# A change to a kernel

A Trainium2 kernel in raw Bass. Each change is traced through the code before it is run; then its result is given, and at the end why.

## The inputs

From the reference program:

~~~python
kernel_name = 'mk_macaron_d1_jaxref_r8_06f719'
~~~

The reference program's inputs, by name, type and shape:

~~~text
L0_attn_x: float32 [16, 256, 128]
L0_attn_Wq: float32 [128, 128]
L0_attn_Wk: float32 [32, 128]
L0_attn_Wv: float32 [32, 128]
L0_attn_Wg: float32 [32, 128]
L0_attn_Wo: float32 [128, 128]
L0_attn_q_gain: float32 [16]
L0_attn_lambda_param: float32 [16]
L0_ffn_gate_w: float32 [128, 8]
L0_ffn_w_gate: float32 [8, 128, 256]
L0_ffn_w_up: float32 [8, 128, 256]
L0_ffn_w_down: float32 [8, 256, 128]
L0_ffn_ws_gate: float32 [128, 256]
L0_ffn_ws_up: float32 [128, 256]
L0_ffn_ws_down: float32 [256, 128]
~~~

## The kernel

This version passes the check below. Parts that the changes do not touch are left out, as marked.

~~~python
from contextlib import ExitStack
import concourse.bass as bass
from concourse import mybir
F32 = mybir.dt.float32
F32R = mybir.dt.float32r
BF16 = mybir.dt.bfloat16
ALU = mybir.AluOpType
ACT = mybir.ActivationFunctionType
AX = mybir.AxisListType
P = 128
BATCH, SEQ, DIM = 16, 256, 128
TOKT = BATCH * SEQ // P
TILE = 512
SUB = TILE // P
NT = BATCH * SEQ // TILE
E, HID = 8, 256
NCH = (E + 1) * 2
LEAD = 4
HEADS, KVH, HD = 16, 4, 8
HALF = HD // 2
REP = HEADS // KVH
QKV = DIM + 3 * KVH * HD
NH = HEADS + KVH
GRP = 32
LN_EPS = 1e-5
RMS_EPS = 1.1920928955078125e-07
NEG = -1.0e30
UNITS = 24
T_LAG = 4
SLOTS = UNITS + T_LAG
class Links:
    def __init__(self, engine, sem):
        self.engine, self.sem, self.base, self.n = engine, sem, 0, 0
    def done(self, ins, apart=None):
        self.n += 1
        ins.then_inc(self.sem, 1)
        if apart:
            wait_apart(self.engine, self.sem, self.base + self.n, apart)
        else:
            self.engine.wait_ge(self.sem, self.base + self.n)
    def enter(self, i, per):
        self.start, self.per = self.base + self.n, per
        self.base, self.n = self.start + i * per, 0
    def leave(self, times):
        assert self.n == self.per, f"{self.n} steps in the body, not {self.per}"
        self.base, self.n = self.start + times * self.per, 0
def wait_apart(engine, sem, value, passed):
    engine.wait_ge(sem, value)
    engine.sem_inc(passed, 1)
def macaron(nc, x_in, w_gate, w_up, w_down, ws_gate, ws_up, ws_down, gate_w, wqkv, wo, q_gain, lam, rot, out):
    ctx = ExitStack()
    with ctx:
        def sb(name, shape, dt=F32):
            return ctx.enter_context(nc.sbuf_tensor(name, shape, dt))
        def sem(name):
            return ctx.enter_context(nc.semaphore(name))
        bank = [ctx.enter_context(nc.psum_tensor(f"bank{i}", [P, 512], F32)) for i in range(8)]
        g_ps, u_ps, y_ps, xw_ps, prep_ps, fin_ps = bank[0:2], bank[2:4], bank[4], bank[5], bank[6], bank[7]
        s_ps, t_ps, o_ps, a_ps, qT_ps, e_ps = bank[0:2], bank[2:4], bank[4], bank[5], bank[6], bank[7]
        x_sb = sb("x_sb", [P, TOKT, DIM])
        w_raw = sb("w_raw", [P, E + 1, 3, HID])
        w_hi = sb("w_hi", [P, E + 1, 3, HID], F32R)
        w_lo = sb("w_lo", [P, E + 1, 3, HID], F32R)
        pr = w_raw[:].rearrange("p e j d -> p (e j d)")[:, 0:6144].rearrange("p (a j n) -> p a j n", a=2, j=6)
        arena = sb("arena", [P, 7168], F32R)
        def cut(at, *dims):
            size = 1
            for d in dims:
                size *= d
            names_ = "abcd"[:len(dims)]
            flat = arena[:, at:at + size]
            return flat.rearrange(f"p ({' '.join(names_)}) -> p {' '.join(names_)}", **dict(zip(names_, dims)))
# ... lines 73 to 80 left out
        before = sb("before", [P, E, E])
        after = sb("after", [P, E, E])
# ... lines 83 to 140 left out
        S = {n: sem(n) for n in names}
# ... lines 142 to 148 left out
        GROUPS = [[E], [0], [1, 2], [3, 4], [5, 6, 7]]
        w_loaded = [sem(f"w_loaded{n}") for n in range(len(GROUPS))]
        ORDER = [E] + list(range(E))
        x_tok = x_in.rearrange("b (j p) d -> p (b j) d", p=P)
        out_tok = out.rearrange("b (j p) d -> p (b j) d", p=P)
        N_CONST = 4
        N_ATT = 5
        N_SMALL = 5
        SPLIT_AT = {6: [0], 9: [1], NCH: [2], NCH + 1: [3], NCH + 2: [4], NCH + 3: [5, 6, 7, 8]}
        def expert_lo(m):
            return m + 2
        block = ctx.enter_context(nc.Block())
        def nothing(*a):
            pass
        def ffn_stage(stage, step, prep, finish, tail, links=None, per=0, early=nothing):
            t0 = stage * NT
            def tile(t, par, last):
                for n in range(LEAD, NCH):
                    step(t, n, par, False, last)
                    if not last:
                        prep(t + 1, 1 - par, n)
                if not last:
                    for n in range(LEAD):
                        step(t + 1, n, 1 - par, False, False)
                    finish(t, par, last)
                else:
                    tail(t, par)
                    finish(t, par, last)
            for n in range(LEAD, NCH):
                prep(t0, 0, n)
                early(n)
            for n in range(LEAD):
                step(t0, n, 0, True, False)
                early(NCH + n)
            with (links[0].engine if links else engine_of[0]).Fori(0, NT // 2 - 1) as i:
                if links:
                    for li in links:
                        li.enter(i, per)
                tile(t0 + 2 * i, 0, False)
                tile(t0 + 2 * i + 1, 1, False)
            if links:
                for li in links:
                    li.leave(NT // 2 - 1)
            tile(t0 + NT - 2, 0, False)
            tile(t0 + NT - 1, 1, True)
        engine_of = [None]
        def attention(piece, per=0, links=None):
            def step(b, p, scores=True, late=True, tail=True, ahead=True):
                for slot in range(SLOTS):
                    piece(b, p, slot, scores, late, tail, ahead)
            def first():
                for slot in range(SLOTS):
                    piece(-1, 1, slot, False, False, False, True)
            first()
            step(0, 0, late=False, tail=False)
            step(1, 1, tail=False)
            loops = (BATCH - 4) // 2
            with (links[0].engine if links else engine_of[0]).Fori(0, loops) as i:
                if links:
                    for li in links:
                        li.enter(i, per)
                step(2 + 2 * i, 0)
                step(3 + 2 * i, 1)
            if links:
                for li in links:
                    li.leave(loops)
            step(BATCH - 2, 0)
            step(BATCH - 1, 1, ahead=False)
            step(BATCH, 0, scores=False, ahead=False)
            step(BATCH + 1, 1, scores=False, late=False, ahead=False)
        def normed_at(b, slot, first, usual, ahead):
            if isinstance(b, int) and b == -1 and slot == first:
                return True
            return ahead and slot == usual and not (isinstance(b, int) and b == BATCH - 2)
        COMBOS = [(0, 0, True), (1, 0, False), (1, 1, True)]
        S_UNITS = [(half, rep, c) for half in range(2) for rep in range(REP) for c in range(3)]
        S_SLOT = {slot: n for n, slot in enumerate(x for x in range(SLOTS) if x not in (8, 16, 18, 22))}
        @block.sync
        def _(sp):
            sp.dma_start(x_sb[:, 0:SUB, :], x_tok[:, 0:SUB, :]).then_inc(x_loaded, 16)
            for n, group in enumerate(GROUPS):
                e, k = group[0], len(group)
                gates, ups = (ws_gate, ws_up) if e == E else (w_gate[e:e + k], w_up[e:e + k])
                for j, part in enumerate((gates, ups)):
                    src = part if e == E else part.rearrange("e p h -> p e h")
                    dst = w_raw[:, e, j, :] if e == E else w_raw[:, e:e + k, j, :]
                    sp.dma_start(dst, src).then_inc(w_loaded[n], 16)
                for e in group:
                    down = ws_down if e == E else w_down[e]
                    sp.dma_start(w_raw[:, e, 2, :].rearrange("p (c h) -> p c h", c=2),
                                 down.rearrange("(c p) h -> p c h", p=P)).then_inc(w_loaded[n], 16)
            with sp.Fori(1, NT) as t:
                wait_apart(sp, x_loaded, t * 16, passed)
                sp.dma_start(x_sb[:, bass.ds(t * SUB, SUB), :], x_tok[:, bass.ds(t * SUB, SUB), :]).then_inc(x_loaded, 16)
            with sp.Fori(0, NT) as t:
                sp.wait_ge(xnew_done, t + NT + 1)
                sp.dma_start(out_tok[:, bass.ds(t * SUB, SUB), :], x_sb[:, bass.ds(t * SUB, SUB), :]).then_inc(x_stored, 16)
            sp.wait_ge(x_stored, 16 * NT)
        @block.gpsimd
        def _(pool):
# ... lines 249 to 255 left out
            def early(n):
                if n == 4:
                    self_.done(g.memset(before[:], 1.0))
                    self_.done(g.memset(after[:], 1.0))
                    g.affine_select(out=before[:], in_=before[:], compare_op=ALU.is_gt, fill=0.0, base=0,
                                    pattern=[[1, E], [-1, E]], channel_multiplier=0).then_inc(consts, 1)
                    g.affine_select(out=after[:], in_=after[:], compare_op=ALU.is_gt, fill=0.0, base=0,
                                    pattern=[[-1, E], [1, E]], channel_multiplier=0).then_inc(consts, 1)
                    pool.dma_start(wa_raw[:, 0:QKV], wqkv).then_inc(small_loaded, 16)
                    pool.dma_start(wa_raw[:, QKV:], wo).then_inc(small_loaded, 16)
                    pool.dma_start(rot_sb[:], rot.rearrange("(j p) a d -> p j a d", p=P)).then_inc(small_loaded, 16)
                    pool.dma_start(gain_in[:], q_gain.rearrange("(a h) -> a h", a=1).broadcast_to((P, HEADS))).then_inc(small_loaded, 16)
                    pool.dma_start(lam_in[:], lam.rearrange("(a h) -> a h", a=1).broadcast_to((P, HEADS))).then_inc(small_loaded, 16)
                if n == NCH + LEAD - 1:
                    self_.done(g.memset(ident_b[:], 0.0))
                    self_.done(g.memset(mask_b[:], 0.0))
                    g.affine_select(out=ident_b[:], in_=ident_b[:], compare_op=ALU.not_equal, fill=1.0, base=0,
                                    pattern=[[-1, P]], channel_multiplier=1).then_inc(att_consts, 1)
                    g.affine_select(out=mask_b[:], in_=mask_b[:], compare_op=ALU.is_ge, fill=NEG, base=0,
                                    pattern=[[0, KVH], [-1, P]], channel_multiplier=1).then_inc(att_consts, 1)
                    self_.done(g.memset(qs[:].bitcast(F32), 0.0))
                    self_.done(g.memset(ks[:].bitcast(F32), 0.0))
                    self_.done(g.memset(v1[:], 0.0))
                    g.memset(ks[:, :, :, :, 12:14].bitcast(F32), 1.0)
                    g.memset(v1[:, :, :, :, :, HALF:HALF + 1], 1.0)
                    g.memset(eps_col[:], RMS_EPS)
                    g.memset(kb[:].bitcast(F32), 0.0).then_inc(att_consts, 1)
                    pool.wait_ge(small_loaded, 16 * N_SMALL)
                    g.tensor_copy(cc[:, :, 0:HALF], rot_sb[:, :, 0, :])
                    g.tensor_copy(cc[:, :, HALF:HD], rot_sb[:, :, 0, :])
                    g.tensor_copy(ss[:, :, 0:HALF], rot_sb[:, :, 1, :])
                    g.tensor_scalar(ss[:, :, HALF:HD], rot_sb[:, :, 1, :], -1.0, None, ALU.mult)
                    self_.done(g.memset(gain[:], 1.0))
                    for j in range(2):
                        ins = g.tensor_copy(gain[:, j, 0:HEADS], gain_in[:])
                    ins.then_inc(att_consts, 1)
                    for rep in range(REP):
                        for j in range(2):
                            ins = g.tensor_copy(lam_x[:, rep, j, :, :],
                                                lam_in[:].rearrange("p (r i) -> p r i", i=REP)[:, :, rep:rep + 1]
                                                .broadcast_to((P, KVH, HALF)))
                    ins.then_inc(att_consts, 1)
            def power(t):
                wait_apart(pool, stats_done, t + 1, passed)
                self_.done(g.tensor_scalar(rstd[:], mv[:, :, 1], LN_EPS, 1.0, ALU.add, ALU.mult))
                g.tensor_tensor(rstd[:], rstd[:], minus_half[:, 0:SUB], ALU.pow).then_inc(rstd_done, 1)
            def scale(t, par, k):
                pool.wait_ge(wtok_done, t + 1)
                wait_apart(pool, xwT_done, t * E + k - 2, passed)
                for j in range(SUB):
                    ins = g.tensor_scalar(xw[:, k % 2, j, :], xn[:, par, j, :], w_tok[:, par, j, k - 1:k], 1.0,
                                          ALU.mult, ALU.mult)
                ins.then_inc(xw_done, 1)
            def scale_first(t, par, k):
                wait_apart(pool, wtok_done, t + 1, passed)
                for j in range(SUB):
                    ins = g.tensor_scalar(xw[:, k % 2, j, :], xn[:, par, j, :], w_tok[:, par, j, k - 1:k], 1.0,
                                          ALU.mult, ALU.mult)
                ins.then_inc(xw_done, 1)
            def step(t, n, par, first, last):
                if n % 2 == 0 and 3 <= n // 2 + 2 <= E:
                    scale(t, par, n // 2 + 2)
            def prep_at(stage):
                def prep(t, par, n):
                    if n == 4:
                        power(t)
                    if n == 17:
                        for k in (1, 2):
                            (scale_first if isinstance(t, int) and t == 0 else scale)(t, par, k)
                return prep
            def piece(b, p, slot, scores, late, tail, ahead):
                if normed_at(b, slot, 2, 24, ahead):
                    wait_apart(pool, a_stats, b + 2 + (slot == 24), passed)
                    self_.done(g.tensor_scalar(arstd[:], amv[:, :, 1], LN_EPS, 1.0, ALU.add, ALU.mult))
                    g.tensor_tensor(arstd[:], arstd[:], minus_half[:, 0:2], ALU.pow).then_inc(a_rstd, 1)
                if ahead and slot == 11:
                    wait_apart(pool, a_r0, b + 2, passed)
                    self_.done(g.tensor_scalar(ma[:], ms[:], 1.0 / HD, RMS_EPS, ALU.mult, ALU.add))
                    self_.done(g.tensor_tensor(ma[:], ma[:], r0[:], ALU.mult))
                    self_.done(g.tensor_tensor(ma[:], ma[:], r0[:], ALU.mult), apart=passed)
                    self_.done(g.tensor_scalar(ma[:], ma[:], -0.5, 1.5, ALU.mult, ALU.add))
                    self_.done(g.tensor_tensor(ma[:], ma[:], r0[:], ALU.mult))
                    g.tensor_tensor(rq[:], ma[:], gain[:], ALU.mult).then_inc(a_rq, 1)
                u = slot - T_LAG
                if late and u >= 0:
                    hp, j = u // 6, u % 6
                    wait_apart(pool, exp_done, (b - 1) * UNITS + u + 1, passed)
                    if j < 4:
                        v = pr[:, hp % 2, j, :].rearrange("p (i q) -> p i q", i=2)[:, :, 0:P]
                        pat = [[0, 2], [1, P]]
                    else:
                        v = pr[:, hp % 2, j, :].rearrange("p (i q) -> p i q", i=4)
                        pat = [[0, 4], [1, P]]
                    g.affine_select(out=v, in_=v, compare_op=ALU.is_ge, fill=0.0, base=0,
                                    pattern=pat, channel_multiplier=-1).then_inc(sel_done, 1)
            engine_of[0] = pool
            ffn_stage(0, step, prep_at(0), nothing, nothing, [self_], 2, early)
            pool.wait_ge(att_consts, N_ATT)
            attention(piece, 2 * 6, [self_])
            ffn_stage(1, step, prep_at(1), nothing, nothing, [self_], 2)
        @block.scalar
        def _(act):
            s = nc.scalar
            self_ = Links(act, act_self)
            engine_of[0] = act
            def expert_hi(m):
                n = [ORDER[m] in group for group in GROUPS].index(True)
                act.wait_ge(w_loaded[n], 16 * (2 + len(GROUPS[n])))
                s.copy(w_hi[:, ORDER[m]], w_raw[:, ORDER[m]]).then_inc(w_hi_done, 1)
            def early(n):
                if n == 5:
                    act.wait_ge(gw_loaded, 16)
                    s.copy(gw_hi[:], gw_raw[:]).then_inc(w_hi_done, 1)
                if n in SPLIT_AT:
                    for m in SPLIT_AT[n]:
                        expert_hi(m)
                if n == NCH + LEAD - 1:
                    act.wait_ge(small_loaded, 16 * N_SMALL)
                    s.copy(wa_hi[:], wa_raw[:]).then_inc(w_hi_done, 1)
            def step(t, n, par, first, last):
                c = t * NCH + n
                act.wait_ge(g_done, c + 1)
                if not (isinstance(t, int) and t == 0 and n < 2):
                    act.wait_ge(hid_done, c - 1)
                s.activation(act_g[:, n % 2, :], g_ps[n % 2][:], ACT.Silu).then_inc(silu_done, 1)
                if not (first and n == 0):
                    top(t, n - 1)
                if n % 2 == 0 and n // 2 + 1 <= E:
                    k = n // 2 + 1
                    act.wait_ge(xwT_done, t * E + k)
                    if not (isinstance(t, int) and t == 0 and k < 3):
                        act.wait_ge(u_done, c - 2 if k > 2 else c - 1)
                    s.copy(xw_hi[:, k % 2, :], xw_ps[:]).then_inc(xwhi_done, 1)
                if n == 1 and not first:
                    output(t - 1)
            def top(t, n):
                m = t * NCH + n
                act.wait_ge(hid_done, m + 1)
                if not (isinstance(t, int) and t == 0 and n < 3):
                    act.wait_ge(down_done, m - 2)
                s.copy(h_hi[:, n % 3, :], hid[:, n % 2, :]).then_inc(hhi_done, 1)
            def output(t):
                act.wait_ge(down_done, (t + 1) * NCH)
                s.activation(y_sb[:], y_ps[:], ACT.Copy, scale=0.5).then_inc(y_done, 1)
            def prep(t, par, n):
                if n == 7:
                    act.wait_ge(xnT_done, t + 1)
                    s.copy(x_hi[:, par, :], prep_ps[:]).then_inc(xhi_done, 1)
                if n == 10:
                    act.wait_ge(lsub_done, t + 1)
                    s.activation(th[:], lsub[:], ACT.Tanh, scale=0.5).then_inc(tanh_done, 1)
            def tail(t, par):
                top(t, NCH - 1)
                output(t)
            def piece(b, p, slot, scores, late, tail, ahead):
                if late and slot in (3, 8, 12, 18):
                    hp = (3, 8, 12, 18).index(slot)
                    act.wait_ge(q2T_done, (b - 1) * 4 + hp + 1)
                    s.copy(q2[:, hp // 2, 2 * (hp % 2):2 * (hp % 2) + 2, :],
                           qT_ps[:].rearrange("p (i q) -> p i q", i=2)).then_inc(q2_done, 1)
                if ahead and slot == 5:
                    act.wait_ge(a_xnT, b + 2)
                    s.copy(xa_hi[:], a_ps[:, 0:2 * P]).then_inc(a_xhi, 1)
                if ahead and slot == 8:
                    act.wait_ge(a_proj, b + 2)
                    if not (isinstance(b, int) and b == -1):
                        act.wait_ge(a_stack, 2 * b + 2)
                        act.wait_ge(a_v, b + 1)
                    pj = a_ps[:, 0:2 * QKV].rearrange("p (j c) -> p j c", j=2)
                    s.activation(sq[:].rearrange("p j h d -> p j (h d)"), pj[:, :, 0:NH * HD], ACT.Square)
                    s.copy(qkv[:], pj).then_inc(a_qkv, 1)
                    s.activation(eg[:], pj[:, :, QKV - KVH * HD:QKV], ACT.Exp, scale=-1.0).then_inc(a_eg, 1)
                if ahead and slot == 10:
                    act.wait_ge(a_ms, b + 2)
                    self_.done(s.activation(lnm[:], ms[:], ACT.Ln, bias=eps_col[:], scale=1.0 / HD))
                    s.activation(r0[:], lnm[:], ACT.Exp, scale=-0.5).then_inc(a_r0, 1)
                if ahead and slot == 22:
                    place_keys(b + 1, 1 - p, 0)
                if scores and slot == 0:
                    place_keys(b, p, 1)
                if ahead and slot in (23, 26):
                    place_queries(b + 1, 1 - p, (slot - 23) // 3)
                if scores and slot in (6, 10):
                    place_queries(b, p, 2 + (slot - 6) // 4)
                u = slot - T_LAG
                if late and u >= 0:
                    hp = u // 6
                    act.wait_ge(t_done, (b - 1) * UNITS + u + 1)
                    if u % 6 == 0 and not (isinstance(b, int) and b == 1 and hp < 2):
                        act.wait_ge(pv_done, (b - 1) * 4 + hp - 1)
                    s.activation(pr[:, hp % 2, u % 6, :], t_ps[u % 2][:], ACT.Exp, scale=float(HALF) ** -0.5)\
                        .then_inc(exp_done, 1)
                if late and slot in (14, 20, 26):
                    outputs((b - 1) * 4 + (slot - 14) // 6, (slot - 14) // 6, isinstance(b, int) and b == 1)
                if tail and slot == 4:
                    outputs((b - 2) * 4 + 3, 3, False)
                if tail and slot == 11:
                    act.wait_ge(yaT_done, b - 1)
                    s.copy(ya_hi[:], e_ps[:, 0:2 * P]).then_inc(yahi_done, 1)
            def place_queries(b, p, hp):
                act.wait_ge(a_q1T, b * 4 + hp + 1)
                s.copy(q1[:, p, hp // 2, 2 * (hp % 2):2 * (hp % 2) + 2, :],
                       qT_ps[:].rearrange("p (i q) -> p i q", i=2)).then_inc(a_q1, 1)
            def place_keys(b, p, half):
                act.wait_ge(a_kT, 2 * b + half + 1)
                if not (isinstance(b, int) and b < 2):
                    act.wait_ge(t_done, (b - 2) * UNITS + (half + 1) * UNITS // 2)
                for r in range(KVH):
                    rows = slice(GRP * r, GRP * r + GRP)
                    ins = s.copy(kb[rows, p, half, r, :], a_ps[rows, half * 256:half * 256 + 256])
                ins.then_inc(a_kb, 1)
            def outputs(count, hp, fresh):
                act.wait_ge(pv_done, count + 1)
                if not (fresh and hp < 2):
                    act.wait_ge(oT_done, count - 1)
                s.copy(o_sb[:, hp % 2, :], o_ps[:]).then_inc(o_done, 1)
            ffn_stage(0, step, prep, nothing, tail, early=early)
            act.wait_ge(att_consts, N_ATT)
            act.preload_act_table_set("natural_log_exp_and_others")
            attention(piece, 2, [self_])
            ffn_stage(1, step, prep, nothing, tail)
        @block.vector
        def _(dve):
            v = nc.vector
            engine_of[0] = dve
            self_ = Links(dve, dve_self)
            def early(n):
                if n == 5:
                    dve.wait_ge(w_hi_done, 1)
                    v.tensor_tensor(gw_lo[:], gw_raw[:], gw_hi[:].bitcast(F32), ALU.subtract).then_inc(w_lo_done, 1)
                if n == 9:
                    dve.wait_ge(consts, N_CONST)
                if n in SPLIT_AT:
                    for m in SPLIT_AT[n]:
                        e = ORDER[m]
                        dve.wait_ge(w_hi_done, m + 2)
                        v.tensor_tensor(w_lo[:, e], w_raw[:, e], w_hi[:, e].bitcast(F32), ALU.subtract).then_inc(w_lo_done, 1)
                if n == NCH + LEAD - 1:
                    dve.wait_ge(w_hi_done, E + 3)
                    v.tensor_tensor(wa_lo[:], wa_raw[:], wa_hi[:].bitcast(F32), ALU.subtract).then_inc(w_lo_done, 1)
            def step(t, n, par, first, last):
                c = t * NCH + n
                dve.wait_ge(silu_done, c + 1)
                dve.wait_ge(u_done, c + 1)
                if not (isinstance(t, int) and t == 0 and n < 2):
                    dve.wait_ge(hlo_done, c - 1)
                v.tensor_tensor(hid[:, n % 2, :], act_g[:, n % 2, :], u_ps[n % 2][:], ALU.mult).then_inc(hid_done, 1)
                if not (first and n == 0):
                    rest(t, n - 1)
                if n % 2 == 0 and n // 2 + 1 <= E:
                    k = n // 2 + 1
                    dve.wait_ge(xwhi_done, t * E + k)
                    v.tensor_tensor(xw_lo[:, k % 2, :], xw_ps[:], xw_hi[:, k % 2, :].bitcast(F32),
                                    ALU.subtract).then_inc(xwlo_done, 1)
            def rest(t, n):
                dve.wait_ge(hhi_done, t * NCH + n + 1)
                v.tensor_tensor(h_lo[:, n % 3, :], hid[:, n % 2, :], h_hi[:, n % 3, :].bitcast(F32),
                                ALU.subtract).then_inc(hlo_done, 1)
            def prep_at(stage):
                def prep(t, par, n):
                    tl = t - stage * NT
                    if n == 4:
                        if stage == 0:
                            dve.wait_ge(x_loaded, tl * 16 + 16)
                        for j in range(SUB):
                            ins = v.bn_stats(st[:, j, :], x_sb[:, bass.ds(tl * SUB + j, 1), :].rearrange("p a d -> p (a d)"))
                        self_.done(ins, apart=passed)
                        for j in range(SUB):
                            ins = v.bn_aggr(mv[:, j, :], st[:, j, :])
                        ins.then_inc(stats_done, 1)
                    if n == 5:
                        dve.wait_ge(rstd_done, t + 1)
                        for j in range(SUB):
                            ins = v.tensor_scalar(xn[:, par, j, :],
                                                  x_sb[:, bass.ds(tl * SUB + j, 1), :].rearrange("p a d -> p (a d)"),
                                                  mv[:, j, 0:1], rstd[:, j:j + 1], ALU.subtract, ALU.mult)
                        ins.then_inc(xn_done, 1)
                    if n == 7:
                        dve.wait_ge(xhi_done, t + 1)
                        v.tensor_tensor(x_lo[:, par, :], prep_ps[:], x_hi[:, par, :].bitcast(F32),
                                        ALU.subtract).then_inc(xlo_done, 1)
                    if n == 9:
                        dve.wait_ge(logits_done, t + 1)
                        lg = fin_ps[:, 0:SUB * E].rearrange("p (j e) -> p j e", j=SUB)
                        self_.done(v.tensor_reduce(lmax[:], lg, AX.X, ALU.max))
                        v.tensor_tensor(lsub[:], lg, lmax[:].rearrange("p (j a) -> p j a", a=1).broadcast_to((P, SUB, E)),
                                        ALU.subtract).then_inc(lsub_done, 1)
                    if 10 <= n <= 16:
                        gate(t, par, n - 10)
                return prep
            def gate(t, par, part):
# ... lines 547 to 550 left out
                if part == 0:
                    dve.wait_ge(lsub_done, t + 1)
                    for j in range(SUB):
                        v.tensor_tensor(cmp_ge[:, j], pj[j], pe_[j], ALU.is_ge)
# ... lines 555 to 584 left out
            def finish_at(stage):
                def finish(t, par, last):
                    tl = t - stage * NT
                    dve.wait_ge(yT_done, t + 1)
                    xs = x_sb[:, bass.ds(tl * SUB, SUB), :].rearrange("p j d -> p (j d)")
                    v.tensor_tensor(xs, xs, fin_ps[:], ALU.add).then_inc(xnew_done, 1)
                return finish
            def tail(t, par):
                rest(t, NCH - 1)
            def piece(b, p, slot, scores, late, tail, ahead):
                if ahead:
                    project(b + 1, 1 - p, slot)
                if normed_at(b, slot, 1, 23, ahead):
                    statistics(b + 1 + (slot == 23))
                if normed_at(b, slot, 3, 26, ahead):
                    norm(b + 1 + (slot == 26))
                if scores and slot == 4:
                    gated_values(b, p)
                if scores and slot == 0 and not (isinstance(b, int) and b < 2):
                    dve.wait_ge(m_done, b - 1)
                if scores and slot in S_SLOT:
                    n = S_SLOT[slot]
                    half, rep, c = S_UNITS[n]
                    dve.wait_ge(s_done, b * UNITS + n + 1)
                    v.tensor_reduce(mx[:, p, c, half, rep, :], s_ps[n % 2][:].rearrange("p (r k) -> p r k", r=KVH),
                                    AX.X, ALU.max).then_inc(max_done, 1)
                if late and slot == 0:
                    maxima(b - 1, 1 - p)
                if late and slot in (17, 23):
                    normalise((b - 1) * 4 + (slot - 17) // 6, (slot - 17) // 6)
                if tail and slot == 1:
                    normalise((b - 2) * 4 + 2, 2)
                if tail and slot == 7:
                    normalise((b - 2) * 4 + 3, 3)
                if tail and slot == 8:
                    combine(b - 2)
                if tail and slot == 12:
                    dve.wait_ge(yahi_done, b - 1)
                    v.tensor_tensor(ya_lo[:], e_ps[:, 0:2 * P], ya_hi[:].bitcast(F32), ALU.subtract).then_inc(yalo_done, 1)
                if tail and slot == 14:
                    dve.wait_ge(wo_done, b - 1)
                    xs = x_sb[:, bass.ds((b - 2) * 2, 2), :].rearrange("p j d -> p (j d)")
                    v.tensor_tensor(xs, xs, e_ps[:, 2 * P:4 * P], ALU.add).then_inc(att_done, 1)
# ... lines 628 to 649 left out
            def statistics(b):
                for j in range(2):
                    ins = v.bn_stats(ast[:, j, :], x_sb[:, bass.ds(b * 2 + j, 1), :].rearrange("p a d -> p (a d)"))
                self_.done(ins, apart=passed)
                for j in range(2):
                    ins = v.bn_aggr(amv[:, j, :], ast[:, j, :])
                ins.then_inc(a_stats, 1)
# ... lines 657 to 713 left out
            def normalise(count, hp):
                dve.wait_ge(oT_done, count + 1)
                o = e_ps[:].rearrange("p (g c) -> p g c", c=GRP)
                self_.done(v.reciprocal(rden[:], o[:, :, HALF]))
                v.tensor_tensor(an[:, hp // 2, hp % 2], o[:, :, 0:HALF],
                                rden[:].rearrange("p (g a) -> p g a", a=1).broadcast_to((P, 16, HALF)),
                                ALU.mult).then_inc(an_done, 1)
            def combine(b):
                dve.wait_ge(an_done, (b + 1) * 4)
                flat = an[:].rearrange("p h i g d -> p h (i g d)")
                self_.done(v.tensor_tensor(lt[:], flat[:, 1, :], lam_x[:].rearrange("p i j r d -> p (i j r d)"), ALU.mult))
                a1 = flat[:, 0, :].rearrange("p (i j r d) -> p j i r d", i=REP, j=2, r=KVH)
                l2 = lt[:].rearrange("p (i j r d) -> p j i r d", i=REP, j=2, r=KVH)
                for j in range(2):
                    yo = ya[:, j].rearrange("p (r i) d -> p i r d", i=REP)
                    v.tensor_tensor(yo[:, :, :, 0:HALF], a1[:, j], l2[:, j], ALU.subtract)
                    ins = v.tensor_tensor(yo[:, :, :, HALF:HD], a1[:, j], l2[:, j], ALU.add)
                ins.then_inc(ya_done, 1)
            ffn_stage(0, step, prep_at(0), finish_at(0), tail, [self_], 2 * DVE_FFN, early)
            dve.wait_ge(att_consts, N_ATT)
            attention(piece, 2 * DVE_ATT, [self_])
            dve.wait_ge(att_done, BATCH)
            ffn_stage(1, step, prep_at(1), finish_at(1), tail, [self_], 2 * DVE_FFN)
        @block.tensor
        def _(pe):
            t_ = nc.tensor
            engine_of[0] = pe
            pe.wait_ge(consts, N_CONST)
            def product(o, w_h, w_l, m_h, m_l, start=True, stop=True):
                t_.matmul(o, w_h, m_h, start=start, stop=False)
                t_.matmul(o, w_l, m_h, start=False, stop=False)
                return t_.matmul(o, w_h, m_l, start=False, stop=stop)
            def step(t, n, par, first, last):
                c = t * NCH + n
                e, h = ORDER[n // 2], (n % 2) * P
                zero = isinstance(t, int) and t == 0
                if n % 2 == 0:
                    pe.wait_ge(w_lo_done, expert_lo(n // 2))
                if n == 0:
                    pe.wait_ge(xhi_done, t + 1)
                    pe.wait_ge(xlo_done, t + 1)
                if not (zero and n < 2):
                    pe.wait_ge(silu_done, c - 1)
                product(g_ps[n % 2][:], w_hi[:, e, 0, h:h + P], w_lo[:, e, 0, h:h + P],
                        x_hi[:, par, :], x_lo[:, par, :]).then_inc(g_done, 1)
                if not (zero and n < 2):
                    pe.wait_ge(hid_done, c - 1)
                k = n // 2
                if k:
                    pe.wait_ge(xwhi_done, t * E + k)
                    pe.wait_ge(xwlo_done, t * E + k)
                    mh, ml = xw_hi[:, k % 2, :], xw_lo[:, k % 2, :]
                else:
                    mh, ml = x_hi[:, par, :], x_lo[:, par, :]
                product(u_ps[n % 2][:], w_hi[:, e, 1, h:h + P], w_lo[:, e, 1, h:h + P], mh, ml).then_inc(u_done, 1)
                if n % 2 == 0 and n // 2 + 1 <= E:
                    k = n // 2 + 1
                    pe.wait_ge(xw_done, t * E + k)
                    if not (zero and k == 1):
                        pe.wait_ge(xwlo_done, t * E + k - 1)
                    for j in range(SUB):
                        ins = t_.transpose(xw_ps[:, j * P:(j + 1) * P], xw[:, k % 2, j, :], ident)
                    ins.then_inc(xwT_done, 1)
                if n >= 2 or not first:
                    down(t, n - 2) if n >= 2 else down(t - 1, n - 2 + NCH)
            def down(t, n):
                c = t * NCH + n
                e, q = ORDER[n // 2], (n % 2) * P
                pe.wait_ge(hhi_done, c + 1)
                pe.wait_ge(hlo_done, c + 1)
                if n == 0 and not (isinstance(t, int) and t == 0):
                    pe.wait_ge(y_done, t)
                product(y_ps[:], w_hi[:, e, 2, q:q + P], w_lo[:, e, 2, q:q + P], h_hi[:, n % 3, :], h_lo[:, n % 3, :],
                        start=n == 0, stop=n == NCH - 1).then_inc(down_done, 1)
            def prep(t, par, n):
                if n == 6:
                    pe.wait_ge(xn_done, t + 1)
                    for j in range(SUB):
                        ins = t_.transpose(prep_ps[:, j * P:(j + 1) * P], xn[:, par, j, :], ident)
                    ins.then_inc(xnT_done, 1)
                if n == 8:
                    pe.wait_ge(xhi_done, t + 1)
                    pe.wait_ge(xlo_done, t + 1)
                    if isinstance(t, int) and t == 0:
                        pe.wait_ge(w_lo_done, 1)
                    for j in range(SUB):
                        q = slice(j * P, (j + 1) * P)
                        ins = product(fin_ps[:, j * E:(j + 1) * E], x_hi[:, par, q], x_lo[:, par, q], gw_hi[:], gw_lo[:])
                    ins.then_inc(logits_done, 1)
            def tail(t, par):
                down(t, NCH - 2)
                down(t, NCH - 1)
            def finish(t, par, last):
                pe.wait_ge(y_done, t + 1)
                pe.wait_ge(lsub_done, t + 1 if last else t + 2)
                for j in range(SUB):
                    ins = t_.transpose(fin_ps[:, j * P:(j + 1) * P], y_sb[:, j * P:(j + 1) * P], ident)
                ins.then_inc(yT_done, 1)
            def piece(b, p, slot, scores, late, tail, ahead):
                if scores and slot in S_SLOT:
# ... lines 814 to 816 left out
                    pe.wait_ge(a_q1, b * 4 + half * 2 + rep // 2 + 1)
                    pe.wait_ge(a_kb, b * 2 + half + 1)
                    if not (isinstance(b, int) and b == 0 and n < 2):
                        pe.wait_ge(max_done, b * UNITS + n - 1)
                    o = s_ps[n % 2][:].rearrange("p (r k) -> p r k", r=KVH)
                    if edge:
                        t_.matmul(o, ident_b[:], mask_b[:], start=True, stop=False)
                    t_.matmul(o, q1[:, p, half, rep, qt * P:(qt + 1) * P], kb[:, p, half, :, kt * P:(kt + 1) * P],
                              start=not edge, stop=True).then_inc(s_done, 1)
                u = slot - T_LAG
                if late and u >= 0:
                    hp, j = u // 6, u % 6
                    half, i0 = hp // 2, 2 * (hp % 2)
                    if j == 0:
                        pe.wait_ge(q2_done, (b - 1) * 4 + hp + 1)
                    if not (isinstance(b, int) and b == 1 and u < 2):
                        pe.wait_ge(exp_done, (b - 1) * UNITS + u - 1)
# ... lines 834 to 836 left out
                    else:
                        for r in (2 * (j - 4), 2 * (j - 4) + 1):
                            ins = t_.matmul(t_ps[u % 2][:, (r % 2) * 256:(r % 2) * 256 + 256],
                                            kb[:, 1 - p, half, r, P:2 * P], q2[:, half, i0:i0 + 2, P:2 * P],
                                            start=True, stop=True)
                    ins.then_inc(t_done, 1)
                if late and slot in (2, 7, 11, 17):
                    hp = (2, 7, 11, 17).index(slot)
                    pe.wait_ge(m_done, b)
                    if hp == 3:
                        pe.wait_ge(q2_done, (b - 1) * 4 + 3)
                    else:
                        pe.wait_ge(a_q1, b * 4 + 2 + hp if scores else BATCH * 4)
                    if hp == 1 and not scores:
                        pe.wait_ge(q2_done, (b - 1) * 4 + 1)
                    if hp == 2 and not scores:
                        pe.wait_ge(q2_done, (b - 1) * 4 + 2)
                    turn_queries(1 - p, hp).then_inc(q2T_done, 1)
                if scores and slot in (5, 9):
                    hp = 2 + (slot - 5) // 4
                    pe.wait_ge(a_stack, 2 * b + 2)
                    if late:
                        pe.wait_ge(q2_done, (b - 1) * 4 + hp - 1)
                    else:
                        pe.wait_ge(a_q1, b * 4 + hp)
# ... lines 862 to 864 left out
                if late and slot in (12, 13, 18, 19, 24, 25):
                    values(b - 1, (slot - 12) // 6, slot % 2, 1 - p, isinstance(b, int) and b == 1)
                if late and slot in (16, 22):
                    turn_outputs((b - 1) * 4 + (slot - 16) // 6, (slot - 16) // 6, isinstance(b, int) and b == 1, b)
                if tail and slot == 0:
                    turn_outputs((b - 2) * 4 + 2, 2, False, b)
                if tail and slot in (2, 3):
                    values(b - 2, 3, slot % 2, p, False)
                if tail and slot == 6:
                    turn_outputs((b - 2) * 4 + 3, 3, False, b)
                if tail and slot == 10:
                    pe.wait_ge(ya_done, b - 1)
                    pe.wait_ge(an_done, (b - 1) * 4)
                    for j in range(2):
                        ins = t_.transpose(e_ps[:, j * P:(j + 1) * P], ya[:, j].rearrange("p h d -> p (h d)"), ident)
                    ins.then_inc(yaT_done, 1)
                if tail and slot == 13:
                    pe.wait_ge(yahi_done, b - 1)
                    pe.wait_ge(yalo_done, b - 1)
# ... lines 884 to 887 left out
            def turn_queries(p, hp):
                half, i0 = hp // 2, 2 * (hp % 2)
                for i in range(2):
                    for j in range(2):
                        o = (2 * i + j) * P
                        ins = t_.transpose(qT_ps[:, o:o + P].bitcast(F32R), qs[:, p, j, half, i0 + i].rearrange("p r c -> p (r c)"), ident_r[:])
                return ins
            def project(b, p, slot, late):
                if slot == 4:
                    pe.wait_ge(a_xn, b + 1)
                    if not (isinstance(b, int) and b == 0):
                        pe.wait_ge(a_kb, b * 2)
                    for j in range(2):
                        ins = t_.transpose(a_ps[:, j * P:(j + 1) * P], xa[:, j, :], ident)
# ... lines 902 to 928 left out
            def values(batch, hp, kt, p, fresh):
                count, half = batch * 4 + hp, hp // 2
                if kt == 0:
                    pe.wait_ge(sel_done, count * 6 + 4)
                    pe.wait_ge(a_v, batch + 1)
                    if not (fresh and hp == 0):
                        pe.wait_ge(o_done, count)
                    for r in range(KVH):
                        t_.matmul(o_ps[GRP * r:GRP * r + GRP, :], v1[:, p, 0, half, r, :], pr[:, hp % 2, r, :],
                                  start=True, stop=False)
                else:
                    pe.wait_ge(sel_done, (count + 1) * 6)
                    for r in range(KVH):
                        ins = t_.matmul(o_ps[GRP * r:GRP * r + GRP, :].rearrange("p (i q) -> p i q", i=2)[:, :, P:2 * P],
                                        v1[:, p, 1, half, r, :],
                                        pr[:, hp % 2, 4 + r // 2, (r % 2) * 256:(r % 2) * 256 + 256].rearrange("p (i q) -> p i q", i=2),
                                        start=False, stop=True)
                    ins.then_inc(pv_done, 1)
            def turn_outputs(count, hp, fresh, b):
                pe.wait_ge(o_done, count + 1)
                if not (fresh and hp == 0):
                    pe.wait_ge(an_done, count)
                if hp == 0 and not fresh and not (isinstance(b, int) and b < 2):
                    pe.wait_ge(att_done, b - 1)
                for i in range(4):
                    ins = t_.transpose(e_ps[:, i * P:(i + 1) * P], o_sb[:, hp % 2, i * P:(i + 1) * P], ident)
                ins.then_inc(oT_done, 1)
            ffn_stage(0, step, prep, finish, tail)
            pe.wait_ge(xnew_done, NT)
            pe.wait_ge(xwlo_done, NT * E)
            pe.wait_ge(att_consts, N_ATT)
            pe.wait_ge(w_lo_done, expert_lo(E + 1))
            attention(piece)
            pe.wait_ge(att_done, BATCH)
            pe.wait_ge(a_kb, 2 * BATCH)
            pe.wait_ge(exp_done, BATCH * UNITS)
            pe.wait_ge(max_done, BATCH * UNITS)
            ffn_stage(1, step, prep, finish, tail)
DVE_FFN = 12
DVE_ATT = 17
def kernel(**inputs):
    import numpy as np
    import concourse.bacc as bacc
    from concourse.bass_utils import run_bass_kernel_spmd
    g = {k: np.asarray(v) for k, v in inputs.items()}
    angles = np.arange(0, HD, 2, dtype=np.float32) / np.float32(HD) * np.float32(np.pi)
    pos = np.arange(SEQ, dtype=np.float32)
    radius = np.float32(1.0) / (np.float32(1.0) + pos[:, None] * np.float32(0.01))
    ang = (pos[:, None] * angles[None, :]).astype(np.float32)
    rot = np.stack([radius * np.cos(ang.astype(np.float64)).astype(np.float32),
                    radius * np.sin(ang.astype(np.float64)).astype(np.float32)], axis=1).astype(np.float32)
    send = {
        "x": g["L0_attn_x"], "w_gate": g["L0_ffn_w_gate"], "w_up": g["L0_ffn_w_up"], "w_down": g["L0_ffn_w_down"],
        "ws_gate": g["L0_ffn_ws_gate"], "ws_up": g["L0_ffn_ws_up"], "ws_down": g["L0_ffn_ws_down"],
        "gate_w": g["L0_ffn_gate_w"],
        "wqkv": np.concatenate([g["L0_attn_Wq"], g["L0_attn_Wk"], g["L0_attn_Wv"], g["L0_attn_Wg"]], axis=0).T,
        "wo": g["L0_attn_Wo"].T, "q_gain": g["L0_attn_q_gain"], "lam": g["L0_attn_lambda_param"], "rot": rot,
    }
    nc = bacc.Bacc("TRN2", target_bir_lowering=False, num_devices=1)
    arrays, args = {}, []
    for name, a in send.items():
        a = np.ascontiguousarray(a)
        arrays[f"in_{name}_dram"] = a
        args.append(nc.dram_tensor(f"in_{name}_dram", a.shape, mybir.dt.from_np(a.dtype), kind="ExternalInput").ap())
    o = nc.dram_tensor("out_0_dram", (BATCH, SEQ, DIM), F32, kind="ExternalOutput").ap()
    macaron(nc, *args, o)
    r = run_bass_kernel_spmd(nc, [arrays], core_ids=[0])
    return r.results[0]["out_0_dram"]
~~~

## The check

Each version is built for the chip and then run in the instruction-level simulator with its race detector on. The run must end, and the outputs must be finite and agree with the reference within bounds. A version can fail by a data race, a semaphore race, a deadlock, NaN or inf, wrong values, a read of memory that it has not written, or a refusal by the build. The simulator fills memory that was never written with NaN and refuses most reads of bytes that still belong to an earlier tile. The race detector takes semaphore waits and drains, with what follows from them, as order. Queue order serves between TensorE's matmuls and transposes, except in the row-tile case below; on another engine it does not order a compute instruction's write after an earlier compute instruction's read, whatever the distance. It also counts as data races, when nothing orders them, two engines on one PSUM bank and 32-partition quadrant, reads included; two matmuls from different row tiles of one tiling mode into one bank and quadrant; and two Pool instructions in which different Q7 cores both read or both write the same 16 partitions, the cores being counted from each operand's start partition. A wait on an engine's compute instruction covers its earlier compute instructions. Most reads of SBUF or PSUM bytes last written under another tensor's name are refused, padding included.

## Change 1, to the kernel above

~~~diff
--- before.py
+++ after.py
@@ -56,7 +56,7 @@
             return ctx.enter_context(nc.semaphore(name))
         bank = [ctx.enter_context(nc.psum_tensor(f"bank{i}", [P, 512], F32)) for i in range(8)]
         g_ps, u_ps, y_ps, xw_ps, prep_ps, fin_ps = bank[0:2], bank[2:4], bank[4], bank[5], bank[6], bank[7]
-        s_ps, t_ps, o_ps, a_ps, qT_ps, e_ps = bank[0:2], bank[2:4], bank[4], bank[5], bank[6], bank[7]
+        s_ps, t_ps, o_ps, qT_ps, a_ps, e_ps = bank[0:2], bank[2:4], bank[4], bank[5], bank[6], bank[7]
         x_sb = sb("x_sb", [P, TOKT, DIM])
         w_raw = sb("w_raw", [P, E + 1, 3, HID])
         w_hi = sb("w_hi", [P, E + 1, 3, HID], F32R)
@@ -160,7 +160,7 @@
         block = ctx.enter_context(nc.Block())
         def nothing(*a):
             pass
-        def ffn_stage(stage, step, prep, finish, tail, links=None, per=0, early=nothing):
+        def ffn_stage(stage, step, prep, finish, tail, links=None, per=0, early=nothing, begun=False):
             t0 = stage * NT
             def tile(t, par, last):
                 for n in range(LEAD, NCH):
@@ -174,12 +174,13 @@
                 else:
                     tail(t, par)
                     finish(t, par, last)
-            for n in range(LEAD, NCH):
-                prep(t0, 0, n)
-                early(n)
-            for n in range(LEAD):
-                step(t0, n, 0, True, False)
-                early(NCH + n)
+            if not begun:
+                for n in range(LEAD, NCH):
+                    prep(t0, 0, n)
+                    early(n)
+                for n in range(LEAD):
+                    step(t0, n, 0, True, False)
+                    early(NCH + n)
             with (links[0].engine if links else engine_of[0]).Fori(0, NT // 2 - 1) as i:
                 if links:
                     for li in links:
@@ -192,10 +193,22 @@
             tile(t0 + NT - 2, 0, False)
             tile(t0 + NT - 1, 1, True)
         engine_of = [None]
-        def attention(piece, per=0, links=None):
+        PREP_AFTER = {(0, 20): 4, (0, 22): 5, (0, 24): 6, (0, 26): 7, (1, 1): 8, (1, 3): 9, (1, 4): 10, (1, 5): 11,
+                      (1, 6): 12, (1, 7): 13, (1, 9): 14, (1, 10): 15, (1, 11): 16, (1, 12): 17}
+        STEP_AFTER = {(1, 8): 0, (1, 10): 1, (1, 13): 2, (1, 15): 3}
+        def start_ffn(step, prep):
+            def after(late, slot):
+                if (late, slot) in PREP_AFTER:
+                    prep(NT, 0, PREP_AFTER[late, slot])
+                if (late, slot) in STEP_AFTER:
+                    step(NT, STEP_AFTER[late, slot], 0, True, False)
+            return after
+        def attention(piece, per=0, links=None, after=nothing):
             def step(b, p, scores=True, late=True, tail=True, ahead=True):
                 for slot in range(SLOTS):
                     piece(b, p, slot, scores, late, tail, ahead)
+                    if isinstance(b, int) and b >= BATCH:
+                        after(b - BATCH, slot)
             def first():
                 for slot in range(SLOTS):
                     piece(-1, 1, slot, False, False, False, True)
@@ -351,8 +364,8 @@
             engine_of[0] = pool
             ffn_stage(0, step, prep_at(0), nothing, nothing, [self_], 2, early)
             pool.wait_ge(att_consts, N_ATT)
-            attention(piece, 2 * 6, [self_])
-            ffn_stage(1, step, prep_at(1), nothing, nothing, [self_], 2)
+            attention(piece, 2 * 6, [self_], start_ffn(step, prep_at(1)))
+            ffn_stage(1, step, prep_at(1), nothing, nothing, [self_], 2, begun=True)
         @block.scalar
         def _(act):
             s = nc.scalar
@@ -375,6 +388,8 @@
             def step(t, n, par, first, last):
                 c = t * NCH + n
                 act.wait_ge(g_done, c + 1)
+                if isinstance(t, int) and t == NT and n == 0:
+                    act.wait_ge(oT_done, 4 * BATCH)
                 if not (isinstance(t, int) and t == 0 and n < 2):
                     act.wait_ge(hid_done, c - 1)
                 s.activation(act_g[:, n % 2, :], g_ps[n % 2][:], ACT.Silu).then_inc(silu_done, 1)
@@ -400,6 +415,8 @@
             def prep(t, par, n):
                 if n == 7:
                     act.wait_ge(xnT_done, t + 1)
+                    if isinstance(t, int) and t == NT:
+                        act.wait_ge(s_done, BATCH * UNITS)
                     s.copy(x_hi[:, par, :], prep_ps[:]).then_inc(xhi_done, 1)
                 if n == 10:
                     act.wait_ge(lsub_done, t + 1)
@@ -472,8 +489,8 @@
             ffn_stage(0, step, prep, nothing, tail, early=early)
             act.wait_ge(att_consts, N_ATT)
             act.preload_act_table_set("natural_log_exp_and_others")
-            attention(piece, 2, [self_])
-            ffn_stage(1, step, prep, nothing, tail)
+            attention(piece, 2, [self_], start_ffn(step, prep))
+            ffn_stage(1, step, prep, nothing, tail, begun=True)
         @block.vector
         def _(dve):
             v = nc.vector
@@ -509,6 +526,8 @@
                                     ALU.subtract).then_inc(xwlo_done, 1)
             def rest(t, n):
                 dve.wait_ge(hhi_done, t * NCH + n + 1)
+                if isinstance(t, int) and t == NT and n == 0:
+                    dve.wait_ge(t_done, BATCH * UNITS)
                 v.tensor_tensor(h_lo[:, n % 3, :], hid[:, n % 2, :], h_hi[:, n % 3, :].bitcast(F32),
                                 ALU.subtract).then_inc(hlo_done, 1)
             def prep_at(stage):
@@ -517,6 +536,8 @@
                     if n == 4:
                         if stage == 0:
                             dve.wait_ge(x_loaded, tl * 16 + 16)
+                        elif isinstance(t, int) and t == NT:
+                            dve.wait_ge(att_done, TILE // SEQ)
                         for j in range(SUB):
                             ins = v.bn_stats(st[:, j, :], x_sb[:, bass.ds(tl * SUB + j, 1), :].rearrange("p a d -> p (a d)"))
                         self_.done(ins, apart=passed)
@@ -731,9 +752,9 @@
                 ins.then_inc(ya_done, 1)
             ffn_stage(0, step, prep_at(0), finish_at(0), tail, [self_], 2 * DVE_FFN, early)
             dve.wait_ge(att_consts, N_ATT)
-            attention(piece, 2 * DVE_ATT, [self_])
+            attention(piece, 2 * DVE_ATT, [self_], start_ffn(step, prep_at(1)))
             dve.wait_ge(att_done, BATCH)
-            ffn_stage(1, step, prep_at(1), finish_at(1), tail, [self_], 2 * DVE_FFN)
+            ffn_stage(1, step, prep_at(1), finish_at(1), tail, [self_], 2 * DVE_FFN, begun=True)
         @block.tensor
         def _(pe):
             t_ = nc.tensor
@@ -749,6 +770,12 @@
                 zero = isinstance(t, int) and t == 0
                 if n % 2 == 0:
                     pe.wait_ge(w_lo_done, expert_lo(n // 2))
+                if isinstance(t, int) and t == NT and n == 0:
+                    pe.wait_ge(max_done, BATCH * UNITS)
+                    pe.wait_ge(exp_done, BATCH * UNITS)
+                    pe.wait_ge(q2_done, 4 * BATCH)
+                if isinstance(t, int) and t == NT and n == 2:
+                    pe.wait_ge(o_done, 4 * BATCH)
                 if n == 0:
                     pe.wait_ge(xhi_done, t + 1)
                     pe.wait_ge(xlo_done, t + 1)
@@ -788,6 +815,8 @@
             def prep(t, par, n):
                 if n == 6:
                     pe.wait_ge(xn_done, t + 1)
+                    if isinstance(t, int) and t == NT:
+                        pe.wait_ge(a_kb, 2 * BATCH)
                     for j in range(SUB):
                         ins = t_.transpose(prep_ps[:, j * P:(j + 1) * P], xn[:, par, j, :], ident)
                     ins.then_inc(xnT_done, 1)
@@ -796,6 +825,8 @@
                     pe.wait_ge(xlo_done, t + 1)
                     if isinstance(t, int) and t == 0:
                         pe.wait_ge(w_lo_done, 1)
+                    if isinstance(t, int) and t == NT:
+                        pe.wait_ge(an_done, 4 * BATCH - 1)
                     for j in range(SUB):
                         q = slice(j * P, (j + 1) * P)
                         ins = product(fin_ps[:, j * E:(j + 1) * E], x_hi[:, par, q], x_lo[:, par, q], gw_hi[:], gw_lo[:])
@@ -871,6 +902,8 @@
                 if tail and slot in (2, 3):
                     values(b - 2, 3, slot % 2, p, False)
                 if tail and slot == 6:
+                    if isinstance(b, int) and b == BATCH + 1:
+                        pe.wait_ge(lsub_done, NT + 1)
                     turn_outputs((b - 2) * 4 + 3, 3, False, b)
                 if tail and slot == 10:
                     pe.wait_ge(ya_done, b - 1)
@@ -958,12 +991,9 @@
             pe.wait_ge(xwlo_done, NT * E)
             pe.wait_ge(att_consts, N_ATT)
             pe.wait_ge(w_lo_done, expert_lo(E + 1))
-            attention(piece)
+            attention(piece, after=start_ffn(step, prep))
             pe.wait_ge(att_done, BATCH)
-            pe.wait_ge(a_kb, 2 * BATCH)
-            pe.wait_ge(exp_done, BATCH * UNITS)
-            pe.wait_ge(max_done, BATCH * UNITS)
-            ffn_stage(1, step, prep, finish, tail)
+            ffn_stage(1, step, prep, finish, tail, begun=True)
 DVE_FFN = 12
 DVE_ATT = 17
 def kernel(**inputs):
~~~

### Trace

1. The diff, in order.
- `qT_ps, a_ps` swap: `qT_ps` becomes bank 5 (shared with `xw_ps`), `a_ps` becomes bank 6 (shared with `prep_ps`).
- `ffn_stage(..., begun=False)`: with `begun=True` the opening preps and steps 0 to 3 are skipped.
- `PREP_AFTER`, `STEP_AFTER`, `start_ffn`: these opening pieces of tile `NT` = 8 are issued after slots of attention steps b = 16 and 17 (key 0 or 1).
- `attention(..., after)`: the callback runs after each `piece` for integer b >= 16.
- Pool, ACT, DVE, PE: all four pass `start_ffn` and `begun=True`.
- ACT: `oT_done` 64 before the first Silu; `s_done` 384 before `x_hi`.
- DVE: `t_done` 384 before `h_lo`; `att_done` 2 before the first `bn_stats`.
- PE: `max_done` 384, `exp_done` 384, `q2_done` 64 at step 0; `o_done` 64 at step 2; `a_kb` 32 at prep 6; `an_done` 63 at prep 8; `lsub_done` 9 before the last `turn_outputs`. Three waits after `attention` go.

2. Partly left out: the `arena` cuts, `gate`, `maxima`, `norm`, `project`, `gated_values`, `piece`. Overlaps of attention and FFN buffers inside `arena` cannot be checked from the printed lines.

3. Bank swap on entering attention. Is bank 5 free when `qT_ps` is first written? PE has `pe.wait_ge(xwlo_done, NT * E)`, the last DVE read of `xw_ps`, and ACT's read precedes it through `xwhi_done`. Bank 6 was last read for `x_lo`, and PE waited `xlo_done` for every tile before its matmuls. Both are closed.

4. Opening preps, b = 16. `bn_stats` at (0,20) reads rows of batches 0 and 1. `att_done` 2 covers those DVE adds. Pool `power` at (0,20) waits `stats_done` 9; DVE at (0,22) waits `rstd_done` 9; PE at (0,24) waits `xn_done` 9 and `a_kb` 32. The printed reads of `a_ps` end with the key copies counted by `a_kb`, so the write to bank 6 is ordered. ACT at (0,26) waits `xnT_done` 9, and DVE then waits `xhi_done` 9.

5. Can these block each other? DVE at (0,22) needs Pool past slot 20, where Pool waits `exp_done` for u = 16. That needs ACT and PE at slot 20 only. PE at (0,24) needs DVE at (0,22), whose last printed PE dependency is `oT_done` 61, issued at PE slot 16. No cycle appears here.

6. Bank 7, b = 17. PE slot 0 issues `turn_outputs` count 62; DVE slot 1 normalises it, making `an_done` 63. PE prep 8 at (1,1) waits for 63, then writes logits into `fin_ps`. DVE prep 9 at (1,3) reads them and raises `lsub_done` to 9; its own `lmax` reduction is covered by `self_.done`. PE slot 6 waits `lsub_done` 9 before overwriting the bank with count 63. The columns of the output product were released earlier by `att_done` 15 in the hp 0 turn of batch 15. The bank is ordered and there is no cycle.

7. Link counts. `Links.done` calls outside a loop just advance `n`, and `enter` starts from `base + n`. The `leave` assertion counts only loop bodies, which did not change. DVE's shifted dones are therefore numbered consistently. Closed.

8. Activation tables. ACT in b = 17 runs no Exp, so Tanh at (1,4) and Silu at (1,8) do not interleave with the attention set. The passing version also reached Silu after attention with no explicit preload. The Trainium skill's ScalarE page says a back-end pass places a table load before each activation that needs one.

9. Step 0 at (1,8), t = 8, c = 8 * 18 = 144. By that point DVE has run prep n = 10, 11, 12, 13 at slots 4, 5, 6, 7, so only gate parts 0 to 3 are issued. Parts 4, 5, 6 belong to n = 14, 15, 16 at slots 9, 10, 11. Does step 0 need the gate's result?

10. PE `step(8, 0)`: the waits `max_done`, `exp_done` and `q2_done` are all reachable, since attention's late work ended in b = 16. The g and u products run. Then n % 2 == 0 gives k = 1, and PE executes `pe.wait_ge(xw_done, t * E + k)`, that is 65. Tiles 0 to 7 gave 64. The 65th increment comes from Pool's `scale(8, 0, 1)`.

11. Pool: `scale` for k = 1 is called only `if n == 17`, placed at (1,12). Pool's own `step(8, 0)` does nothing, as n // 2 + 2 = 2 is below 3. Pool `scale` begins with `pool.wait_ge(wtok_done, t + 1)`, that is 9. The `xwT_done` wait is 8*8 + 1 - 2 = 63 and is already met.

12. DVE at (1,8): after `combine(15)` it runs `step(8, 0)`. `silu_done` 145 and `u_done` 145 can arrive: ACT's `oT_done` 64 was issued at PE slot 6, ahead of step 0. It writes `hid`, skips `rest` since `first and n == 0`, and then for k = 1 executes `dve.wait_ge(xwhi_done, t * E + k)`, value 65.

13. ACT `step(8, 0)`: after Silu it executes `act.wait_ge(xwT_done, t * E + k)`, value 65, and only then copies `xw_hi` and raises `xwhi_done`. PE's transposes give `xwT_done` 65 only after `xw_done` 65.

14. The chain is DVE (1,8) on `xwhi_done` 65, from ACT on `xwT_done` 65, from PE on `xw_done` 65, from Pool (1,12) on `wtok_done` 9, from DVE's gate. Where is the gate's `wtok_done` increment? That line is left out. However, the gate has seven parts at n = 10 to 16, Pool consumes `w_tok` at n = 17, and `w_tok` is the weight that `scale` reads. An increment within parts 0 to 3 would leave three parts after the result. If the increment lies in any of parts 4 to 6, DVE cannot reach it: those are queued behind its own wait at (1,8).

15. Did the old order avoid this? `for n in range(LEAD, NCH): prep(...)` finished n = 4 to 17 before any `step`, and `tile` likewise runs every prep of t + 1 before steps 0 to 3. The new tables alone put step 0 ahead of preps 14 to 17.

16. Remaining places. Step 1 at (1,10) and later steps come after the block. Removed PE waits reappear as `a_kb` 32 at prep 6, and `exp_done` and `max_done` at step 0. PE's `att_done` wait remains after `attention`.

17. Weighing: the printed reuse of banks 6 and 7 is closed by `a_kb` 32, `an_done` 63 and `lsub_done` 9. Hidden `arena` overlaps could race, but nothing printed shows one. The cycle of step 14 would occur on every schedule, with the unseen increment most probably in the final gate part. The forecast is that the four engines stop in step 0 of tile 8 and the run deadlocks.

Verdict before the run: it deadlocks (chance of passing: 6 in 100).

### Result

The version deadlocked.

~~~text
DeadlockException: Deadlock detected!
simulate(): machine quiescent with 9 timeline(s) still parked — deadlock:
  Core 0: DVE waits for ACT, ACT waits for PE, PE waits for PL, PL waits for DVE.
  The program has branches, so an instruction said to be still to come may never run.
  Core 0: DVE is stuck at I-5922 (TensorTensor, kernel.py:525): xwhi_done (Sem120) is 64 and must be >= 65. ACT I-3003 (TensorCopy, kernel.py:403) would add 1, but comes 1 instruction after I-3002, where ACT is stuck; 31 more instructions would add to it.
  Core 0: ACT is stuck at I-3002 (EventSemaphore, just before kernel.py:403): xwT_done (Sem119) is 64 and must be >= 65. PE I-10653 (Matmult, kernel.py:802) would add 1, but comes 4 instructions after I-10649, where PE is stuck; 31 more instructions would add to it.
  Core 0: PE is stuck at I-10649 (EventSemaphore, just before kernel.py:802): xw_done (Sem118) is 64 and must be >= 65. PL I-1175 (TensorScalarPtr, kernel.py:319) would add 1, but comes 4 instructions after I-1171, where PL is stuck; 31 more instructions would add to it.
  Core 0: PL is stuck at I-1171 (EventSemaphore, just before kernel.py:319): wtok_done (Sem117) is 8 and must be >= 9. DVE I-5947 (TensorTensor, kernel.py:603) would add 1, but comes 15 instructions after I-5922, where DVE is stuck; 3 more instructions would add to it.
  ... th
~~~

## Trying a fix

Step 14 of the trace found this: DVE holds at `xwhi_done` 64 of 65, ACT at `xwT_done`, PE at `xw_done`, Pool at `wtok_done` 8 of 9. `STEP_AFTER` must place step 0 behind prep 17, which `PREP_AFTER` puts at (1, 12), on all four engines.

~~~diff
--- before.py
+++ after.py
@@ -196,5 +196,5 @@
         PREP_AFTER = {(0, 20): 4, (0, 22): 5, (0, 24): 6, (0, 26): 7, (1, 1): 8, (1, 3): 9, (1, 4): 10, (1, 5): 11,
                       (1, 6): 12, (1, 7): 13, (1, 9): 14, (1, 10): 15, (1, 11): 16, (1, 12): 17}
-        STEP_AFTER = {(1, 8): 0, (1, 10): 1, (1, 13): 2, (1, 15): 3}
+        STEP_AFTER = {(1, 13): 0, (1, 15): 1, (1, 17): 2, (1, 19): 3}
         def start_ffn(step, prep):
             def after(late, slot):
~~~

DVE now issues the whole gate by slot 11 and Pool its two scales at slot 12, so `wtok_done` 9 and `xw_done` 65 no longer depend on step 0. The output product at PE slot 13 precedes step 0, and DVE's add at slot 14, behind DVE's own step 0, has a wait of its own only for that product. No count changes. The remaining risk is an `arena` overlap in left-out lines, between early FFN writes and late attention reads, which the deadlock may have hidden. Chance of passing: 77 in 100.

The patched version passed the check.

The run confirms that the cycle is gone and no other fault shows in the simulator; the patched version was not run on a chip. The patch cures the fault and keeps the preps where change 1 put them, but gives up the early issue of steps 0 and 1 among slots 8 to 12. The last attention work printed for b = 17 is DVE's add at slot 14, so steps 1 to 3 now come after it. "must place step 0 behind prep 17" is too strong: the chain needs DVE's step 0 only behind the gate's `wtok_done` increment, which comes in prep 16 at the latest.

## Why change 1 failed

The rule is each engine's program order, from the code and the message: an increment issued behind a wait that depends on it never comes. Before the change, the opening loops of `ffn_stage` ran every prep ahead of step 0, so no step waited for a later gate part. A chip would hang too, since these waits are the kernel's own instructions; the failing version was not run there.

The trace in hindsight. The forecast was right, and step 14 decided it: its chain is the message's cycle, engine by engine.

Steps 14 and 17 rested on left-out gate lines, placing the `wtok_done` increment in parts 4 to 6 by inference. The message settles that it comes after DVE's stuck instruction, without naming the part. Step 17 is wrong in one detail, that all four engines stop in step 0: Pool stops in the `scale` of prep 17, as step 11 has it.

The failing run stopped before step 0 was complete and left the `arena` doubt of step 2 open. The patched version keeps the bank swap and the waits of steps 3 to 6, and the simulator, race detector on, found no fault in it, in `arena` or elsewhere. That holds for its slots, with step 0 at (1, 13), not for step 0 at (1, 8).

To carry over. When stages of a pipeline are interleaved through slot tables, check for each wait of an engine that every increment of the same engine on which the wait depends, directly or through other engines, is issued before it; here the gate had to raise `wtok_done` before DVE's wait in step 0.
